# The drain after the last unit: the final group's z3, h1 and h2 layers split into a three-unit part and a one-unit part, with new PSUM bank assignments

A Trainium2 kernel in raw Bass, reviewed for correctness before it was run.

## The reference

~~~python
import numpy as np
import jax
import jax.numpy as jnp
def _softmax(x, axis=-1):
    return jax.nn.softmax(x, axis=axis)
def _gelu(x):
    return jax.nn.gelu(x, approximate=True)
def _silu(x):
    return jax.nn.silu(x)
def _sigmoid(x):
    return jax.nn.sigmoid(x)
def _layernorm(x, axis=-1, eps=1e-05):
    m = jnp.mean(x, axis=axis, keepdims=True)
    v = jnp.var(x, axis=axis, keepdims=True)
    return (x - m) / jnp.sqrt(v + eps)
def _scatter_add(tgt, idx, src, axis=0):
    return tgt.at[idx].add(src)
def _segment_sum(src, seg, n):
    return jax.ops.segment_sum(src, seg, n)
kernel_name = 'mk_dlrm_tower_d1_rec_r8_d8b130'
def setup_inputs(seed: int=0):
    np.random.seed(seed)
    _w = jnp.asarray
    def _rec_inputs():
        import jax
        import jax.numpy as jnp
        _tk = jax.random.key(seed)
        dense_ctx = jax.random.normal(jax.random.fold_in(_tk, 190), (1024, 16), jnp.float32)
        ids = jnp.stack([jax.random.randint(jax.random.fold_in(_tk, 200 + f), (1024,), 0, v, jnp.int32) for f, v in enumerate([125000, 1250, 1000, 1000, 1000, 125000, 12500, 1250, 1250, 1000, 125000, 12500, 125000, 1000, 12500, 1000, 1250, 1000, 125000, 1250, 1000, 1000, 1250, 1250])], axis=1)
        tbl_0 = 0.05 * jax.random.normal(jax.random.fold_in(_tk, 500 + 0), (125000, 16), jnp.float32)
        tbl_1 = 0.05 * jax.random.normal(jax.random.fold_in(_tk, 500 + 1), (1250, 16), jnp.float32)
        tbl_2 = 0.05 * jax.random.normal(jax.random.fold_in(_tk, 500 + 2), (1000, 16), jnp.float32)
        tbl_3 = 0.05 * jax.random.normal(jax.random.fold_in(_tk, 500 + 3), (1000, 16), jnp.float32)
        tbl_4 = 0.05 * jax.random.normal(jax.random.fold_in(_tk, 500 + 4), (1000, 16), jnp.float32)
        tbl_5 = 0.05 * jax.random.normal(jax.random.fold_in(_tk, 500 + 5), (125000, 16), jnp.float32)
        tbl_6 = 0.05 * jax.random.normal(jax.random.fold_in(_tk, 500 + 6), (12500, 16), jnp.float32)
        tbl_7 = 0.05 * jax.random.normal(jax.random.fold_in(_tk, 500 + 7), (1250, 16), jnp.float32)
        tbl_8 = 0.05 * jax.random.normal(jax.random.fold_in(_tk, 500 + 8), (1250, 16), jnp.float32)
        tbl_9 = 0.05 * jax.random.normal(jax.random.fold_in(_tk, 500 + 9), (1000, 16), jnp.float32)
        tbl_10 = 0.05 * jax.random.normal(jax.random.fold_in(_tk, 500 + 10), (125000, 16), jnp.float32)
        tbl_11 = 0.05 * jax.random.normal(jax.random.fold_in(_tk, 500 + 11), (12500, 16), jnp.float32)
        tbl_12 = 0.05 * jax.random.normal(jax.random.fold_in(_tk, 500 + 12), (125000, 16), jnp.float32)
        tbl_13 = 0.05 * jax.random.normal(jax.random.fold_in(_tk, 500 + 13), (1000, 16), jnp.float32)
        tbl_14 = 0.05 * jax.random.normal(jax.random.fold_in(_tk, 500 + 14), (12500, 16), jnp.float32)
        tbl_15 = 0.05 * jax.random.normal(jax.random.fold_in(_tk, 500 + 15), (1000, 16), jnp.float32)
        tbl_16 = 0.05 * jax.random.normal(jax.random.fold_in(_tk, 500 + 16), (1250, 16), jnp.float32)
        tbl_17 = 0.05 * jax.random.normal(jax.random.fold_in(_tk, 500 + 17), (1000, 16), jnp.float32)
        tbl_18 = 0.05 * jax.random.normal(jax.random.fold_in(_tk, 500 + 18), (125000, 16), jnp.float32)
        tbl_19 = 0.05 * jax.random.normal(jax.random.fold_in(_tk, 500 + 19), (1250, 16), jnp.float32)
        tbl_20 = 0.05 * jax.random.normal(jax.random.fold_in(_tk, 500 + 20), (1000, 16), jnp.float32)
        tbl_21 = 0.05 * jax.random.normal(jax.random.fold_in(_tk, 500 + 21), (1000, 16), jnp.float32)
        tbl_22 = 0.05 * jax.random.normal(jax.random.fold_in(_tk, 500 + 22), (1250, 16), jnp.float32)
        tbl_23 = 0.05 * jax.random.normal(jax.random.fold_in(_tk, 500 + 23), (1250, 16), jnp.float32)
        _rk = jax.random.fold_in(_tk, 7)
        W_top1 = 0.0693375 * jax.random.normal(jax.random.fold_in(_tk, 801), (208, 512), jnp.float32)
        W_top2 = 0.0441942 * jax.random.normal(jax.random.fold_in(_tk, 802), (512, 256), jnp.float32)
        W_top3 = 0.0625 * jax.random.normal(jax.random.fold_in(_tk, 803), (256, 1), jnp.float32)
        b_top1 = jnp.zeros((512,), jnp.float32)
        b_top2 = jnp.zeros((256,), jnp.float32)
        return (dense_ctx, ids, tbl_0, tbl_1, tbl_2, tbl_3, tbl_4, tbl_5, tbl_6, tbl_7, tbl_8, tbl_9, tbl_10, tbl_11, tbl_12, tbl_13, tbl_14, tbl_15, tbl_16, tbl_17, tbl_18, tbl_19, tbl_20, tbl_21, tbl_22, tbl_23, W_top1, b_top1, W_top2, b_top2, W_top3)
    dense_ctx, ids, tbl_0, tbl_1, tbl_2, tbl_3, tbl_4, tbl_5, tbl_6, tbl_7, tbl_8, tbl_9, tbl_10, tbl_11, tbl_12, tbl_13, tbl_14, tbl_15, tbl_16, tbl_17, tbl_18, tbl_19, tbl_20, tbl_21, tbl_22, tbl_23, W_top1, b_top1, W_top2, b_top2, W_top3 = _rec_inputs()
    def _L0_rec_setup():
        import jax, jax.numpy as jnp
        import numpy as np
        B, F, D = (512, 24, 16)
        LAYER_SIZES = [64, 64, 64]
        def _cin_forward(X0, Ws):
            F_ = X0.shape[1]
            Xk = X0
            outs = []
            for W in Ws:
                H_prev = Xk.shape[1]
                Wr = W.reshape(F_, H_prev, W.shape[1])
                Xk = jnp.einsum('bfd,bhd,fho->bod', X0, Xk, Wr)
                outs.append(Xk.sum(axis=2))
            return jnp.concatenate(outs, axis=1)
        key = jax.random.key(seed)
        k0, k1, k2, k3 = jax.random.split(key, 4)
        X0 = jax.random.normal(k0, (B, F, D), dtype=jnp.float32)
        prev = F
        Ws = []
        for k, h in zip((k1, k2, k3), LAYER_SIZES):
            Ws.append(jax.random.normal(k, (prev * F, h), dtype=jnp.float32) * 0.01)
            prev = h
        return {'X0': X0, 'W0': Ws[0], 'W1': Ws[1], 'W2': Ws[2]}
    _L0_rec_all = _L0_rec_setup()
    _L0_rec_in = {k: v for k, v in _L0_rec_all.items() if k in ('W0', 'W1', 'W2')}
    del _L0_rec_all
    return {'dense_ctx': dense_ctx, 'ids': ids, 'tbl_0': tbl_0, 'tbl_1': tbl_1, 'tbl_2': tbl_2, 'tbl_3': tbl_3, 'tbl_4': tbl_4, 'tbl_5': tbl_5, 'tbl_6': tbl_6, 'tbl_7': tbl_7, 'tbl_8': tbl_8, 'tbl_9': tbl_9, 'tbl_10': tbl_10, 'tbl_11': tbl_11, 'tbl_12': tbl_12, 'tbl_13': tbl_13, 'tbl_14': tbl_14, 'tbl_15': tbl_15, 'tbl_16': tbl_16, 'tbl_17': tbl_17, 'tbl_18': tbl_18, 'tbl_19': tbl_19, 'tbl_20': tbl_20, 'tbl_21': tbl_21, 'tbl_22': tbl_22, 'tbl_23': tbl_23, 'W_top1': W_top1, 'b_top1': b_top1, 'W_top2': W_top2, 'b_top2': b_top2, 'W_top3': W_top3, 'L0_rec_W0': _L0_rec_in['W0'], 'L0_rec_W1': _L0_rec_in['W1'], 'L0_rec_W2': _L0_rec_in['W2']}
def reference(dense_ctx, ids, tbl_0, tbl_1, tbl_2, tbl_3, tbl_4, tbl_5, tbl_6, tbl_7, tbl_8, tbl_9, tbl_10, tbl_11, tbl_12, tbl_13, tbl_14, tbl_15, tbl_16, tbl_17, tbl_18, tbl_19, tbl_20, tbl_21, tbl_22, tbl_23, W_top1, b_top1, W_top2, b_top2, W_top3, L0_rec_W0, L0_rec_W1, L0_rec_W2):
    import jax
    import jax.numpy as jnp
    def _L0_rec_ref(X0, W0, W1, W2):
        import jax, jax.numpy as jnp
        import numpy as np
        B, F, D = (512, 24, 16)
        LAYER_SIZES = [64, 64, 64]
        def _cin_forward(X0, Ws):
            F_ = X0.shape[1]
            Xk = X0
            outs = []
            for W in Ws:
                H_prev = Xk.shape[1]
                Wr = W.reshape(F_, H_prev, W.shape[1])
                Xk = jnp.einsum('bfd,bhd,fho->bod', X0, Xk, Wr)
                outs.append(Xk.sum(axis=2))
            return jnp.concatenate(outs, axis=1)
        return _cin_forward(X0, (W0, W1, W2))
    e = jnp.stack([tbl_0[ids[:, 0]], tbl_1[ids[:, 1]], tbl_2[ids[:, 2]], tbl_3[ids[:, 3]], tbl_4[ids[:, 4]], tbl_5[ids[:, 5]], tbl_6[ids[:, 6]], tbl_7[ids[:, 7]], tbl_8[ids[:, 8]], tbl_9[ids[:, 9]], tbl_10[ids[:, 10]], tbl_11[ids[:, 11]], tbl_12[ids[:, 12]], tbl_13[ids[:, 13]], tbl_14[ids[:, 14]], tbl_15[ids[:, 15]], tbl_16[ids[:, 16]], tbl_17[ids[:, 17]], tbl_18[ids[:, 18]], tbl_19[ids[:, 19]], tbl_20[ids[:, 20]], tbl_21[ids[:, 21]], tbl_22[ids[:, 22]], tbl_23[ids[:, 23]]], axis=1)
    z = _L0_rec_ref(e, L0_rec_W0, L0_rec_W1, L0_rec_W2)
    z = z.reshape(z.shape[0], -1)
    h = jnp.concatenate([z, dense_ctx], axis=1)
    h = jnp.maximum(h @ W_top1 + b_top1, 0.0)
    h = jnp.maximum(h @ W_top2 + b_top2, 0.0)
    y = h @ W_top3
    return y
_drawn_inputs = setup_inputs
def setup_inputs(seed=0):
    import zlib
    import numpy as np
    out = dict(_drawn_inputs(seed))
    spreads = {'b_top1': (0.0, 0.1), 'b_top2': (0.0, 0.1)}
    factors = {'tbl_0': 8.0,
     'tbl_1': 8.0,
     'tbl_2': 8.0,
     'tbl_3': 8.0,
     'tbl_4': 8.0,
     'tbl_5': 8.0,
     'tbl_6': 8.0,
     'tbl_7': 8.0,
     'tbl_8': 8.0,
     'tbl_9': 8.0,
     'tbl_10': 8.0,
     'tbl_11': 8.0,
     'tbl_12': 8.0,
     'tbl_13': 8.0,
     'tbl_14': 8.0,
     'tbl_15': 8.0,
     'tbl_16': 8.0,
     'tbl_17': 8.0,
     'tbl_18': 8.0,
     'tbl_19': 8.0,
     'tbl_20': 8.0,
     'tbl_21': 8.0,
     'tbl_22': 8.0,
     'tbl_23': 8.0,
     'L0_rec_W0': 8.0,
     'L0_rec_W1': 8.0,
     'L0_rec_W2': 8.0}
    for name, (base, spread) in spreads.items():
        noise = np.random.default_rng([zlib.crc32(name.encode()), seed]).standard_normal(out[name].shape)
        drawn = base * np.exp(spread * noise) if base else spread * noise
        out[name] = jnp.asarray(drawn.astype(out[name].dtype))
    for name, factor in factors.items():
        out[name] = (out[name] * factor).astype(out[name].dtype)
    return out
~~~

## The kernel before

This version passed the check below.

~~~python
from contextlib import ExitStack
import concourse.bass as bass
from concourse import mybir
F32 = mybir.dt.float32
ALU = mybir.AluOpType
ACT = mybir.ActivationFunctionType
AX = mybir.AxisListType
BATCH, F, D, H, DENSE = 1024, 24, 16, 64, 16
M1, M2 = 512, 256
TILE_ROWS = 128
TILES = BATCH // TILE_ROWS
UNITS = 2 * TILES
W = 4
GROUPS = UNITS // W
ROWS_U = TILE_ROWS // 2
COLS = ROWS_U * D
HALF = COLS // 2
RB = 8
PAUSE = 768
KB = HALF // 128
FR, HR = 8, 16
NI, NJ = F // FR, H // HR
NP2 = NI * NJ
J3 = F // 2 + 1
ROWS_Q = KB * RB
GQ = W * ROWS_Q
GROWS = 2 * GQ
QUARTERS = 4
ZR = 5
AS = 3
WARM = (40, 16, 16, 4)
BURST = 3
PER_SLOT = NI + NP2
def x1_at(u):
    return NP2 // 2 if u < 2 else 0
def made_x1(u, i):
    return i + 1 if u == 0 else NI + PER_SLOT * (u - 1) + x1_at(u - 1) + i + 1
def made_x2(u, n):
    return NI + PER_SLOT * u + (NI if u + 1 < UNITS and n >= x1_at(u) else 0) + n + 1
def made_b(u, j):
    return j + 1 if u == 0 else NJ + u
def uses(u):
    return u // 2 + 1
def cin_tower(nc, dense_t, ids, tables, w0a, w0b, w1, w2, wt1, bt1, wt2, bt2, wt3, ident, mask, pick, out):
    x0_dram = nc.dram_tensor("x0_scratch", [TILES, F, 2 * COLS], F32, kind="Internal").ap()
    ctx = ExitStack()
    with ctx:
        def sb(name, shape, dt=F32):
            return ctx.enter_context(nc.sbuf_tensor(name, shape, dt))
        def bank(name, banks=1):
            return ctx.enter_context(nc.psum_tensor(name, [128, 512 * banks], F32))
        def sem(name):
            return ctx.enter_context(nc.semaphore(name))
        ids_sb = sb("ids_sb", [128, TILES * F], mybir.dt.int32)
        id_sb = sb("id_sb", [128, 128])
        mask_sb = sb("mask_sb", [128, RB])
        pick_sb = sb("pick_sb", [128, NJ, 128])
        first_sb = sb("first_sb", [128, RB])
        pause_sb = sb("pause_sb", [128, PAUSE])
        w0_sb = sb("w0_sb", [128, NI, H])
        w0m_sb = sb("w0m_sb", [128, NI, H])
        w0s_sb = sb("w0s_sb", [128, NI, H])
        w1_sb = sb("w1_sb", [128, NI, NJ, H])
        w2_sb = sb("w2_sb", [128, F // 2, H])
        wt1a_sb = sb("wt1a_sb", [H + DENSE, M1])
        wt1b_sb = sb("wt1b_sb", [2 * H, M1])
        wt2_sb = sb("wt2_sb", [128, M1 // 128, M2])
        wt3_sb = sb("wt3_sb", [128, M2 // 128])
        bt1_sb = sb("bt1_sb", [128, M1 // 128])
        bt2_sb = sb("bt2_sb", [128, M2 // 128])
        x0_rows = [sb(f"x0_rows{p}", [128, F * D]) for p in range(2)]
        x0_quarters = [sb(f"x0_quarters{e}", [128, COLS // QUARTERS]) for e in range(2)]
        A = [[sb(f"A{a}{i}", [128, COLS]) for i in range(NI)] for a in range(AS)]
        C = [[sb(f"C{e}{i}", [128, COLS]) for i in range(NI)] for e in range(2)]
        B_sb = [sb(f"B_sb{k}", [128, COLS]) for k in range(NJ - 1)]
        Z = [sb(f"Z{r}", [128, COLS]) for r in range(ZR)]
        x1_sb = [sb(f"x1_sb{e}", [128, HALF]) for e in range(2)]
        x2_sb = sb("x2_sb", [128, HALF])
        x2_rows = sb("x2_rows", [128, KB, 128])
        x0_diag = [sb(f"x0_diag{e}", [128, 2 * KB, 2 * J3, RB]) for e in range(2)]
        G = sb("G", [128, J3, GROWS])
        z1_q = sb("z1_q", [128, BATCH // 2])
        dense_y = sb("dense_y", [2 * DENSE + 1, BATCH])
        dense_sb, y_sb = dense_y[0:DENSE, :], dense_y[2 * DENSE:2 * DENSE + 1, :]
        z1_dense = sb("z1_dense", [H + DENSE, GROWS])
        z23 = sb("z23", [128, GROWS])
        h1 = [sb(f"h1_{m}", [128, GROWS]) for m in range(M1 // 128)]
        h2 = [sb(f"h2_{m}", [128, GROWS]) for m in range(M2 // 128)]
        ps_b = [bank(f"ps_b{e}", 2) for e in range(2)]
        ps_x2, ps_x1, ps_tower = bank("ps_x2"), bank("ps_x1"), bank("ps_tower")
        ps_turn = bank("ps_turn")
        ids_in = sem("ids_in")
        gathered_part = [sem(f"gathered_part{i}") for i in range(NI)]
        gathered = [sem(f"gathered{p}") for p in range(2)]
        part_stored = [sem(f"part_stored{i}") for i in range(NI)]
        x0_stored = [sem(f"x0_stored{p}") for p in range(2)]
        ident_in, mask_in, pick_in, w0_in, w1_in, tower_in = (sem(n) for n in (
            "ident_in", "mask_in", "pick_in", "w0_in", "w1_in", "tower_in"))
        A_in = [[sem(f"A_in{a}{i}") for i in range(NI)] for a in range(AS)]
        C_in = [[sem(f"C_in{e}{i}") for i in range(NI - 1)] for e in range(2)]
        c2_in = sem("c2_in")
        b_in = [sem(f"b_in{k}") for k in range(NJ - 1)]
        quarters_in = [sem(f"quarters_in{e}") for e in range(2)]
        y_stored = sem("y_stored")
        paused = sem("paused")
        z_used, b_made, x2_turned, x0_turned, g_summed = (sem(n) for n in (
            "z_used", "b_made", "x2_turned", "x0_turned", "g_summed"))
        z3_summed, h1_summed, h2_summed, y_summed = (sem(n) for n in (
            "z3_summed", "h1_summed", "h2_summed", "y_summed"))
        c_copied, b_copied = sem("c_copied"), sem("b_copied")
        x1_copied, x2_copied, x2r_copied, diag_ready, g_copied = (sem(n) for n in (
            "x1_copied", "x2_copied", "x2r_copied", "diag_ready", "g_copied"))
        z12_ready, z3_ready, h1_ready, h2_ready, y_ready = (sem(n) for n in (
            "z12_ready", "z3_ready", "h1_ready", "h2_ready", "y_ready"))
        z_ready, z1_ready, w0_ready, diag_fixed = (sem(n) for n in ("z_ready", "z1_ready", "w0_ready", "diag_fixed"))
        def after(engine, semaphore, count):
            if count > 0:
                engine.wait_ge(semaphore, count)
        def wait_stored(engine, t):
            if t == 0:
                for i in range(NI):
                    engine.wait_ge(part_stored[i], 16)
            else:
                engine.wait_ge(x0_stored[t % 2], 16 * ((t + 1) // 2))
        block = ctx.enter_context(nc.Block())
        @block.gpsimd
        def _(pool):
            pool.wait_ge(ids_in, 16)
            def gather(t, f, landed):
                pool.indirect_dma_start(
                    out=x0_rows[t % 2][:, f * D:(f + 1) * D], out_offset=None, in_=tables[f],
                    in_offset=bass.IndirectOffsetOnAxis(ap=ids_sb[:, t * F + f:t * F + f + 1], axis=0),
                ).then_inc(landed, 16)
            for f in range(F):
                gather(0, f, gathered_part[f // FR])
            pool.wait_ge(part_stored[NI - 1], 16)
            for t in range(1, TILES):
                if t >= 2:
                    wait_stored(pool, t - 2)
                for f in range(F):
                    if f % BURST == 0:
                        pool.memset(pause_sb[:, :], 0.0).then_inc(paused, 1)
                        pool.wait_ge(paused, (F * (t - 1) + f) // BURST + 1)
                    after(pool, z_ready, PER_SLOT * (2 * t - 5) + 2 * PER_SLOT * f // F)
                    gather(t, f, gathered[t % 2])
        @block.sync
        def _(sp):
            sp.dma_start(ids_sb[:, :], ids).then_inc(ids_in, 16)
            sp.dma_start(id_sb[:, :], ident).then_inc(ident_in, 16)
            sp.dma_start(mask_sb[:, :], mask).then_inc(mask_in, 16)
            sp.dma_start(w0_sb[:, :, :], w0a).then_inc(w0_in, 16)
            sp.dma_start(w0m_sb[:, :, :], w0b).then_inc(w0_in, 16)
            sp.dma_start(pick_sb[:, :, :], pick).then_inc(pick_in, 16)
            sp.dma_start(w1_sb[:, :, :, :], w1).then_inc(w1_in, 16)
            def store_rows(t, fs, stored):
                v = x0_dram[t:t + 1, fs, :].rearrange("t f (b d) -> (t b) f d", d=D)
                src = x0_rows[t % 2][:, D * fs.start:D * fs.stop].rearrange("p (f d) -> p f d", d=D)
                sp.dma_start(v, src).then_inc(stored, 16)
            def store_tile(t):
                sp.wait_ge(gathered[t % 2], 16 * F * ((t + 1) // 2))
                store_rows(t, slice(0, F), x0_stored[t % 2])
            def rows_of(u, at, n):
                e = u % 2
                return x0_dram[u // 2:u // 2 + 1, at:at + n, COLS * e:COLS * (e + 1)]
            def load_a(u, i):
                sp.dma_start(A[u % AS][i][:, :], rows_of(u, FR * i, FR).to_broadcast([HR, FR, COLS]))\
                    .then_inc(A_in[u % AS][i], 16)
            def load_c(u, i):
                src = rows_of(u, FR * i, HR).rearrange("t f c -> (t f) c").unsqueeze(1)
                sp.dma_start(C[u % 2][i][:, :], src.to_broadcast([HR, FR, COLS])).then_inc(C_in[u % 2][i], 16)
            def load_c2_half(i):
                half = C[0][NI - 1][64:128, :] if i == 0 else C[0][NI - 1][0:64, :]
                src = rows_of(0, FR * i, FR).rearrange("t f c -> (t f) c").unsqueeze(1)
                sp.dma_start(half, src.to_broadcast([FR, FR, COLS])).then_inc(c2_in, 16)
            def load_b(u, k):
                j = k + 1
                if k == 0:
                    sp.wait_ge(x1_copied, u + 1)
                if u > 1:
                    sp.wait_ge(b_copied, (NJ - 1) * (u - 2) + k + 1)
                for q in range(2):
                    src = x1_sb[u % 2][H * q + j:H * (q + 1):NJ, :].unsqueeze(1)
                    sp.dma_start(B_sb[k][:, HALF * q:HALF * (q + 1)], src.to_broadcast([HR, FR, HALF]))\
                        .then_inc(b_in[k], 16)
            def load_quarters(u):
                src = rows_of(u, 0, F).rearrange("t f (h c) -> (t f) h c", h=QUARTERS)
                sp.dma_start(x0_quarters[u % 2][0:QUARTERS * F, :], src).then_inc(quarters_in[u % 2], 16)
            for i in range(NI):
                sp.wait_ge(gathered_part[i], 16 * FR)
                store_rows(0, slice(FR * i, FR * (i + 1)), part_stored[i])
                sp.wait_ge(part_stored[i], 16)
                if i > 0:
                    load_c(0, i - 1)
                load_a(0, i)
                if i != 1:
                    load_c2_half(i)
            for i in range(NI):
                load_a(1, i)
            for i in range(NI - 1):
                load_c(1, i)
            load_quarters(0)
            load_quarters(1)
            for u in range(2, UNITS):
                if u == 2:
                    for k in range(NJ - 1):
                        load_b(u - 1, k)
                    store_tile(1)
                if u % 2 == 0:
                    wait_stored(sp, u // 2)
                sp.wait_ge(z_ready, made_x1(u - 2, NI - 1))
                for i in range(NI - 1):
                    load_c(u, i)
                for i in range(NI):
                    if u >= AS:
                        sp.wait_ge(z_ready, made_x2(u - AS, NP2 - NI + i))
                    load_a(u, i)
                if u > 2:
                    for k in range(NJ - 1):
                        load_b(u - 1, k)
                if u % 2 == 1 and u + 1 < UNITS:
                    store_tile((u + 1) // 2)
                sp.wait_ge(x0_turned, u - 1)
                load_quarters(u)
                if u == W - 1:
                    for dst, src in ((w2_sb[:, :, :], w2), (wt1a_sb[:, :], wt1[0]), (wt1b_sb[:, :], wt1[1]),
                                     (wt2_sb[:, :, :], wt2), (wt3_sb[:, :], wt3), (bt1_sb[:, :], bt1),
                                     (bt2_sb[:, :], bt2), (dense_sb[:, :], dense_t)):
                        sp.dma_start(dst, src).then_inc(tower_in, 16)
            for k in range(NJ - 1):
                load_b(UNITS - 1, k)
            sp.wait_ge(y_ready, GROUPS)
            sp.dma_start(out, y_sb[:, :]).then_inc(y_stored, 16)
            sp.wait_ge(y_stored, 16)
        @block.vector
        def _(dve):
            dve.wait_ge(mask_in, 16)
            for e in range(2):
                for k in range(2 * KB):
                    nc.vector.tensor_copy(x0_diag[e][:, k, F, :], mask_sb[:, :])
                last = nc.vector.memset(x0_diag[e][:, :, F + 1, :], 0.0)
                nc.vector.memset(x0_quarters[e][QUARTERS * F:128, :], 0.0)
            last.then_inc(diag_fixed, 1)
            dve.wait_ge(w0_in, 32)
            nc.vector.tensor_tensor(w0s_sb[:, :, :], w0_sb[:, :, :], w0m_sb[:, :, :], ALU.add)\
                .then_inc(w0_ready, 1)
            def cross1(u, i):
                s = made_x1(u, i) - 1
                dve.wait_ge(A_in[u % AS][i], 16 * (u // AS + 1))
                if i < NI - 1:
                    dve.wait_ge(C_in[u % 2][i], 16 * uses(u))
                elif u == 0:
                    dve.wait_ge(c2_in, 32)
                else:
                    dve.wait_ge(c_copied, 2 * u)
                after(dve, z_used, s - ZR + 1)
                nc.vector.tensor_tensor(Z[s % ZR][:, :], A[u % AS][i][:, :], C[u % 2][i][:, :], ALU.mult).then_inc(z_ready, 1)
            def cross2(u, n):
                s, j, i = made_x2(u, n) - 1, n // NI, n % NI
                if i == 0:
                    if u == 0 or j == 0:
                        dve.wait_ge(b_made, made_b(u, j))
                    else:
                        dve.wait_ge(b_copied, (NJ - 1) * (u - 1) + j)
                after(dve, z_used, s - ZR + 1)
                nc.vector.tensor_tensor(Z[s % ZR][:, :], A[u % AS][i][:, :], ps_b[j % 2][:, :], ALU.mult)\
                    .then_inc(z_ready, 1)
            def sum_x1(u):
                dve.wait_ge(x1_copied, u + 1)
                nc.vector.tensor_reduce(
                    z1_q[:, u * ROWS_Q:(u + 1) * ROWS_Q],
                    x1_sb[u % 2][:, :].rearrange("p (b d) -> p b d", d=D), AX.X, ALU.add)\
                    .then_inc(z1_ready, 1)
            for i in range(NI):
                cross1(0, i)
            sum_x1(0)
            for u in range(UNITS):
                for n in range(NP2):
                    if n == x1_at(u) and u + 1 < UNITS:
                        for i in range(NI):
                            cross1(u + 1, i)
                    cross2(u, n)
                    if n == x1_at(u) + 4 and u + 1 < UNITS:
                        sum_x1(u + 1)
        def mm(out, lhsT, rhs, start=True, stop=True):
            return nc.tensor.matmul(out, lhsT, rhs, start=start, stop=stop)
        @block.tensor
        def _(pe):
            def keep_warm(n):
                for _ in range(n):
                    nc.tensor.transpose(ps_tower[:, 0:128], id_sb[:, :], id_sb[:, :])
            def cross1(u, i):
                s = made_x1(u, i) - 1
                if i == 0:
                    after(pe, x1_copied, u)
                pe.wait_ge(z_ready, s + 1)
                for q in range(2):
                    m = mm(ps_x1[H * q:H * (q + 1), :], w0s_sb[:, i, :], Z[s % ZR][:, HALF * q:HALF * (q + 1)],
                           i == 0, i == NI - 1)
                m.then_inc(z_used, 1)
            def make_b(u, j):
                if j == 0:
                    pe.wait_ge(x1_copied, u + 1)
                if j >= 2:
                    pe.wait_ge(z_ready, made_x2(u, NI * (j - 2) + NI - 1))
                elif u > 0:
                    pe.wait_ge(z_ready, made_x2(u - 1, NI * (j + 2) + NI - 1))
                for q in range(2):
                    m = mm(ps_b[j % 2][:, HALF * q:HALF * (q + 1)], pick_sb[H * q:H * (q + 1), j, :],
                           x1_sb[u % 2][H * q:H * (q + 1), :])
                m.then_inc(b_made, 1)
            def cross2(u, n):
                s, j, i = made_x2(u, n) - 1, n // NI, n % NI
                if n == 0:
                    after(pe, x2_copied, u)
                pe.wait_ge(z_ready, s + 1)
                for q in range(2):
                    m = mm(ps_x2[H * q:H * (q + 1), :], w1_sb[:, i, j, :], Z[s % ZR][:, HALF * q:HALF * (q + 1)],
                           n == 0, n == NP2 - 1)
                m.then_inc(z_used, 1)
            def turn_x2(u):
                pe.wait_ge(x2_copied, u + 1)
                pe.wait_ge(diag_ready, u + 1)
                for k in range(KB):
                    last = nc.tensor.transpose(ps_turn[:, 128 * k:128 * (k + 1)],
                                               x2_sb[:, 128 * k:128 * (k + 1)], id_sb[:, :])
                last.then_inc(x2_turned, 1)
            def turn_x0(u):
                pe.wait_ge(quarters_in[u % 2], 16 * uses(u))
                after(pe, g_copied, 2 * u)
                for k in range(2):
                    last = nc.tensor.transpose(ps_turn[:, 128 * k:128 * (k + 1)],
                                               x0_quarters[u % 2][:, 128 * k:128 * (k + 1)], id_sb[:, :])
                last.then_inc(x0_turned, 1)
            def sum_g(u, q):
                if q == 0:
                    pe.wait_ge(x2r_copied, u + 1)
                else:
                    pe.wait_ge(g_copied, 2 * u + 1)
                for k in range(KB):
                    for par in range(2):
                        last = mm(ps_turn[H * par:H * (par + 1), J3 * RB * k:J3 * RB * (k + 1)],
                                  x2_rows[:, k, H * q:H * (q + 1)],
                                  x0_diag[u % 2][:, KB * q + k, par:2 * J3:2, :])
                last.then_inc(g_summed, 1)
            def sum_z3(g, js=range(F // 2)):
                if js[0] == 0:
                    pe.wait_ge(g_copied, 2 * W * (g + 1))
                    after(pe, y_ready, g)
                for j in js:
                    for q in range(2):
                        last = mm(ps_tower[H * (1 - q):H * (2 - q), 0:GQ], w2_sb[:, j, :],
                                  G[:, j, GQ * q:GQ * (q + 1)], j == 0, j == F // 2 - 1)
                if js[-1] == F // 2 - 1:
                    last.then_inc(z3_summed, 1)
            def sum_h1(g, m, banks=(ps_tower,)):
                if m == 0:
                    pe.wait_ge(z12_ready, 4 * (g + 1))
                    pe.wait_ge(z3_ready, 2 * (g + 1))
                if m >= len(banks):
                    pe.wait_ge(h1_ready, M1 // 128 * g + m + 1 - len(banks))
                ps = banks[m % len(banks)]
                for k, (weights, rows) in enumerate(((wt1a_sb, z1_dense), (wt1b_sb, z23))):
                    for e in range(2):
                        at = 128 * m + 64 * e
                        last = mm(ps[64 * e:64 * (e + 1), 0:GROWS], weights[:, at:at + 64], rows[:, :], k == 0, k == 1)
                last.then_inc(h1_summed, 1)
            def sum_h2(g, m, banks=(ps_tower,)):
                pe.wait_ge(h1_ready, M1 // 128 * (g + 1))
                if m >= len(banks):
                    pe.wait_ge(h2_ready, M2 // 128 * g + m + 1 - len(banks))
                for k in range(M1 // 128):
                    for e in range(2):
                        at = 128 * m + 64 * e
                        last = mm(banks[m % len(banks)][64 * e:64 * (e + 1), 0:GROWS], wt2_sb[:, k, at:at + 64],
                                  h1[k][:, :], k == 0, k == M1 // 128 - 1)
                last.then_inc(h2_summed, 1)
            def sum_y(g):
                pe.wait_ge(h2_ready, M2 // 128 * (g + 1))
                for k in range(M2 // 128):
                    last = mm(ps_tower[0:1, 0:GROWS], wt3_sb[:, k:k + 1], h2[k][:, :], k == 0, k == M2 // 128 - 1)
                last.then_inc(y_summed, 1)
            def tower(g, w, n):
                if w == 0 and n in (8, 9, 10):
                    at = 4 * (n - 8)
                    sum_z3(g, range(at, at + F // 6))
                if w == 1 and n in (1, 5, 8):
                    sum_h1(g, (1, 5, 8).index(n))
                if (w, n) == (2, 1):
                    sum_h1(g, 3)
                if (w, n) == (2, 8):
                    sum_h2(g, 0)
                if (w, n) == (3, 1):
                    sum_h2(g, 1)
                if (w, n) == (3, 8):
                    sum_y(g)
            def slot(u):
                g, w = u // W, u % W
                if u == W:
                    pe.wait_ge(tower_in, 16 * 8)
                for n in range(NP2):
                    if n == x1_at(u) and u + 1 < UNITS:
                        for i in range(NI):
                            cross1(u + 1, i)
                    if n == 0 and u > 1:
                        turn_x2(u - 1)
                    cross2(u, n)
                    if n == 0 and u == 1:
                        turn_x2(u - 1)
                    if n in (2, 5) and u == 0:
                        make_b(u, n // NI + 2)
                    if u > 0 and n in (2, 4):
                        sum_g(u - 1, n // 2 - 1)
                    if n == 7:
                        turn_x0(u)
                        if u + 1 < UNITS:
                            make_b(u + 1, 0)
                    if g > 0:
                        tower(g - 1, w, n)
            pe.wait_ge(ident_in, 16)
            pe.wait_ge(part_stored[1], 16)
            keep_warm(WARM[0])
            pe.wait_ge(w0_ready, 1)
            for i in range(NI):
                cross1(0, i)
                keep_warm(WARM[1 + i])
            pe.wait_ge(pick_in, 16)
            make_b(0, 0)
            make_b(0, 1)
            pe.wait_ge(w1_in, 16)
            pe.wait_ge(diag_fixed, 1)
            for u in range(UNITS):
                slot(u)
            turn_x2(UNITS - 1)
            for q in range(2):
                sum_g(UNITS - 1, q)
            sum_z3(GROUPS - 1)
            for m in range(M1 // 128):
                sum_h1(GROUPS - 1, m, (ps_tower, ps_x1))
            for m in range(M2 // 128):
                sum_h2(GROUPS - 1, m, (ps_tower, ps_x1))
            sum_y(GROUPS - 1)
        @block.scalar
        def _(act):
            def copy_x1(u):
                act.wait_ge(z_used, made_x1(u, NI - 1))
                if u >= 2:
                    act.wait_ge(b_made, made_b(u - 2, NJ - 1))
                    act.wait_ge(z1_ready, u - 1)
                nc.scalar.copy(x1_sb[u % 2][:, :], ps_x1[:, :]).then_inc(x1_copied, 1)
            def copy_c(u):
                for i in range(NI - 1):
                    act.wait_ge(C_in[u % 2][i], 16 * uses(u))
                if u >= 2:
                    act.wait_ge(z_ready, made_x1(u - 2, NI - 1))
                c = C[u % 2]
                nc.scalar.copy(c[NI - 1][0:64, :], c[1][64:128, :]).then_inc(c_copied, 1)
                nc.scalar.copy(c[NI - 1][64:128, :], c[0][0:64, :]).then_inc(c_copied, 1)
            def copy_b(u, k):
                act.wait_ge(b_in[k], 32 * u)
                if k > 0:
                    act.wait_ge(z_ready, made_x2(u, NI * k - 1))
                else:
                    act.wait_ge(z_ready, made_x2(u - 1, NP2 - 1))
                nc.scalar.copy(ps_b[(k + 1) % 2][:, :], B_sb[k][:, :]).then_inc(b_copied, 1)
            def copy_x2(u):
                act.wait_ge(z_used, made_x2(u, NP2 - 1))
                after(act, x2_turned, u)
                nc.scalar.copy(x2_sb[:, :], ps_x2[:, :]).then_inc(x2_copied, 1)
            def copy_x2_rows(u):
                act.wait_ge(x2_turned, u + 1)
                after(act, g_summed, 2 * u)
                nc.scalar.copy(x2_rows[:, :, :].rearrange("p k n -> p (k n)"), ps_turn[:, :])\
                    .then_inc(x2r_copied, 1)
            def spread_x0(u):
                act.wait_ge(x0_turned, u + 1)
                after(act, g_summed, 2 * (u - 1))
                for b in range(RB):
                    last = nc.scalar.activation(
                        x0_diag[u % 2][:, :, 0:F, b].rearrange("p (h k) f -> p k h f", k=2),
                        ps_turn[:, 0:256].rearrange("p (k f h) -> p k h f", k=2, h=QUARTERS)[:, :, :, 0:F],
                        ACT.Copy, scale=mask_sb[:, b:b + 1])
                last.then_inc(diag_ready, 1)
            def copy_g(u, q):
                g, w = u // W, u % W
                act.wait_ge(g_summed, 2 * u + q + 1)
                if w == 0 and q == 0:
                    after(act, z3_summed, g)
                    after(act, z12_ready, 4 * g)
                at = GQ * q + ROWS_Q * w
                nc.scalar.copy(
                    G[:, :, at:at + ROWS_Q].rearrange("p j (k b) -> p k j b", b=RB),
                    ps_turn[:, 0:KB * J3 * RB].rearrange("p (k j b) -> p k j b", k=KB, j=J3))\
                    .then_inc(g_copied, 1)
            def copy_z12(g):
                act.wait_ge(z1_ready, W * (g + 1))
                act.wait_ge(g_copied, 2 * W * (g + 1))
                after(act, h1_summed, M1 // 128 * g)
                for q in range(2):
                    nc.scalar.copy(z1_dense[0:H, GQ * q:GQ * (q + 1)],
                                   z1_q[H * q:H * (q + 1), GQ * g:GQ * (g + 1)]).then_inc(z12_ready, 1)
                nc.scalar.copy(z1_dense[H:H + DENSE, :], dense_sb[:, GROWS * g:GROWS * (g + 1)])\
                    .then_inc(z12_ready, 1)
                nc.scalar.copy(z23[0:H, :], G[0:H, J3 - 1, :]).then_inc(z12_ready, 1)
            def copy_z3(g):
                act.wait_ge(z3_summed, g + 1)
                for q in range(2):
                    nc.scalar.copy(z23[H:2 * H, GQ * q:GQ * (q + 1)], ps_tower[H * (1 - q):H * (2 - q), 0:GQ])\
                        .then_inc(z3_ready, 1)
            def relu_h1(g, m, banks=(ps_tower,)):
                act.wait_ge(h1_summed, M1 // 128 * g + m + 1)
                if m == 0:
                    after(act, h2_summed, M2 // 128 * g)
                nc.scalar.activation(h1[m][:, :], banks[m % len(banks)][:, 0:GROWS], ACT.Relu, bias=bt1_sb[:, m:m + 1])\
                    .then_inc(h1_ready, 1)
            def relu_h2(g, m, banks=(ps_tower,)):
                act.wait_ge(h2_summed, M2 // 128 * g + m + 1)
                if m == 0:
                    after(act, y_summed, g)
                nc.scalar.activation(h2[m][:, :], banks[m % len(banks)][:, 0:GROWS], ACT.Relu, bias=bt2_sb[:, m:m + 1])\
                    .then_inc(h2_ready, 1)
            def copy_y(g):
                act.wait_ge(y_summed, g + 1)
                nc.scalar.copy(y_sb[:, GROWS * g:GROWS * (g + 1)], ps_tower[0:1, 0:GROWS]).then_inc(y_ready, 1)
            def slot(u):
                g, w = u // W, u % W
                if u == W:
                    act.wait_ge(tower_in, 16 * 8)
                towers = g > 0
                if u > 0:
                    copy_x2(u - 1)
                if 2 <= u < UNITS - 1:
                    copy_x1(u + 1)
                if u > 0:
                    copy_x2_rows(u - 1)
                    copy_b(u, 1)
                if towers and w == 1:
                    relu_h1(g - 1, 0)
                if towers and w == 2:
                    relu_h1(g - 1, 3)
                if towers and w == 3:
                    relu_h2(g - 1, 1)
                if u > 0:
                    copy_g(u - 1, 0)
                    copy_b(u, 2)
                    copy_g(u - 1, 1)
                if u == 1:
                    copy_c(2)
                if u < 2:
                    copy_x1(u + 1)
                elif u + 2 < UNITS:
                    copy_c(u + 2)
                if towers and w == 0:
                    copy_z12(g - 1)
                if towers and w == 1:
                    relu_h1(g - 1, 1)
                spread_x0(u)
                if towers and w == 0:
                    copy_z3(g - 1)
                if towers and w == 1:
                    relu_h1(g - 1, 2)
                if towers and w == 2:
                    relu_h2(g - 1, 0)
                if towers and w == 3:
                    copy_y(g - 1)
                if u + 1 < UNITS:
                    copy_b(u + 1, 0)
                if u == 1:
                    copy_c(3)
            act.wait_ge(mask_in, 16)
            nc.scalar.copy(first_sb[:, :], mask_sb[:, :])
            copy_x1(0)
            copy_c(1)
            for u in range(UNITS):
                slot(u)
            copy_x2(UNITS - 1)
            copy_x2_rows(UNITS - 1)
            for q in range(2):
                copy_g(UNITS - 1, q)
            copy_z12(GROUPS - 1)
            copy_z3(GROUPS - 1)
            for m in range(M1 // 128):
                relu_h1(GROUPS - 1, m, (ps_tower, ps_x1))
            for m in range(M2 // 128):
                relu_h2(GROUPS - 1, m, (ps_tower, ps_x1))
            copy_y(GROUPS - 1)
def kernel(**inputs):
    import numpy as np
    import concourse.bacc as bacc
    from concourse import mybir as mb
    from concourse.bass_utils import run_bass_kernel_spmd
    a = {k: np.asarray(v) for k, v in inputs.items()}
    w0 = a["L0_rec_W0"].reshape(F, F, H)
    w0a = np.zeros((HR, FR, NI, H), w0.dtype)
    w0b = np.zeros((HR, FR, NI, H), w0.dtype)
    for i in range(NI):
        for g in range(HR):
            w0a[g, :, i] = w0[FR * i:FR * (i + 1), (FR * i + g) % F]
            if g >= FR:
                w0b[g, :, i] = w0[(FR * i + g) % F, FR * i:FR * (i + 1)]
    w1 = a["L0_rec_W1"].reshape(NI, FR, HR, NJ, H).transpose(2, 1, 0, 3, 4)
    w2 = a["L0_rec_W2"].reshape(F // 2, 128, H).transpose(1, 0, 2)
    wt1 = a["W_top1"]
    pick = np.tile(np.repeat(np.eye(H, dtype=np.float32).reshape(H, HR, NJ).transpose(0, 2, 1), FR, axis=2), (2, 1, 1))
    arrays = {
        "dense_t": a["dense_ctx"].reshape(GROUPS, W, 2, ROWS_Q, DENSE).transpose(4, 0, 2, 1, 3).reshape(DENSE, BATCH),
        "ids": a["ids"].reshape(TILES, 128, F).transpose(1, 0, 2).reshape(128, TILES * F),
        "w0a": w0a.reshape(128, NI, H),
        "w0b": w0b.reshape(128, NI, H),
        "w1": w1.reshape(128, NI, NJ, H),
        "w2": w2,
        "wt1_z1_dense": np.concatenate([wt1[0:H], wt1[3 * H:]], axis=0),
        "wt1_z2_z3": wt1[H:3 * H],
        "bt1": a["b_top1"].reshape(M1 // 128, 128).transpose(1, 0),
        "wt2": a["W_top2"].reshape(M1 // 128, 128, M2).transpose(1, 0, 2),
        "bt2": a["b_top2"].reshape(M2 // 128, 128).transpose(1, 0),
        "wt3": a["W_top3"].reshape(M2 // 128, 128).transpose(1, 0),
        "ident": np.eye(128, dtype=np.float32),
        "mask": np.repeat(np.eye(RB, dtype=np.float32), 128 // RB, axis=0),
        "pick": pick,
    }
    for f in range(F):
        arrays[f"tbl_{f}"] = a[f"tbl_{f}"]
    nc = bacc.Bacc("TRN2", target_bir_lowering=False, num_devices=1)
    arrays = {k: np.ascontiguousarray(v) for k, v in arrays.items()}
    ap = {k: nc.dram_tensor(k, v.shape, mb.dt.from_np(v.dtype), kind="ExternalInput").ap()
          for k, v in arrays.items()}
    out = nc.dram_tensor("y", (1, BATCH), F32, kind="ExternalOutput").ap()
    cin_tower(nc, ap["dense_t"], ap["ids"], [ap[f"tbl_{f}"] for f in range(F)], ap["w0a"], ap["w0b"],
              ap["w1"], ap["w2"], (ap["wt1_z1_dense"], ap["wt1_z2_z3"]), ap["bt1"], ap["wt2"], ap["bt2"],
              ap["wt3"], ap["ident"], ap["mask"], ap["pick"], out)
    y = run_bass_kernel_spmd(nc, [arrays], core_ids=[0]).results[0]["y"]
    return y.reshape(GROUPS, 2, W, ROWS_Q).transpose(0, 2, 1, 3).reshape(BATCH, 1)
~~~

## The change

The change shortens the serial tail after unit 15. Rows of the last group that come from its first three units (96 of every 128 columns) have their z3 summed early, while unit 15 is still being turned; the last 32 columns follow as a second part. Each of the four h1 blocks gets its own bank in the idle `ps_b` tensors, h2 uses `ps_x2` and `ps_turn`, and the second half of the last `sum_g` goes to `ps_x1`, so the tensor engine seldom has to wait for an evacuation.

~~~diff
--- before.py
+++ after.py
@@ -112,8 +112,16 @@
             "x1_copied", "x2_copied", "x2r_copied", "diag_ready", "g_copied"))
         z12_ready, z3_ready, h1_ready, h2_ready, y_ready = (sem(n) for n in (
             "z12_ready", "z3_ready", "h1_ready", "h2_ready", "y_ready"))
         z_ready, z1_ready, w0_ready, diag_fixed = (sem(n) for n in ("z_ready", "z1_ready", "w0_ready", "diag_fixed"))
+        PARTS = ((0, GQ - ROWS_Q), (GQ - ROWS_Q, GQ))
+        def of_part(rows, part):
+            a, b = PARTS[part]
+            return rows.rearrange("p (q c) -> p q c", q=2)[:, :, a:b]
+        def h1_bank(m):
+            return ps_b[m // 2][:, 512 * (m % 2):512 * (m % 2) + GROWS]
+        def h2_bank(m):
+            return (ps_x2, ps_turn)[m]
         def after(engine, semaphore, count):
             if count > 0:
                 engine.wait_ge(semaphore, count)
         def wait_stored(engine, t):
@@ -330,16 +338,16 @@
                 for k in range(2):
                     last = nc.tensor.transpose(ps_turn[:, 128 * k:128 * (k + 1)],
                                                x0_quarters[u % 2][:, 128 * k:128 * (k + 1)], id_sb[:, :])
                 last.then_inc(x0_turned, 1)
-            def sum_g(u, q):
+            def sum_g(u, q, bank=ps_turn):
                 if q == 0:
                     pe.wait_ge(x2r_copied, u + 1)
-                else:
+                elif bank is ps_turn:
                     pe.wait_ge(g_copied, 2 * u + 1)
                 for k in range(KB):
                     for par in range(2):
-                        last = mm(ps_turn[H * par:H * (par + 1), J3 * RB * k:J3 * RB * (k + 1)],
+                        last = mm(bank[H * par:H * (par + 1), J3 * RB * k:J3 * RB * (k + 1)],
                                   x2_rows[:, k, H * q:H * (q + 1)],
                                   x0_diag[u % 2][:, KB * q + k, par:2 * J3:2, :])
                 last.then_inc(g_summed, 1)
             def sum_z3(g, js=range(F // 2)):
@@ -373,13 +381,45 @@
                         at = 128 * m + 64 * e
                         last = mm(banks[m % len(banks)][64 * e:64 * (e + 1), 0:GROWS], wt2_sb[:, k, at:at + 64],
                                   h1[k][:, :], k == 0, k == M1 // 128 - 1)
                 last.then_inc(h2_summed, 1)
-            def sum_y(g):
-                pe.wait_ge(h2_ready, M2 // 128 * (g + 1))
+            def sum_y(g, parts=M2 // 128):
+                pe.wait_ge(h2_ready, M2 // 128 * g + parts)
                 for k in range(M2 // 128):
                     last = mm(ps_tower[0:1, 0:GROWS], wt3_sb[:, k:k + 1], h2[k][:, :], k == 0, k == M2 // 128 - 1)
                 last.then_inc(y_summed, 1)
+            def last_z3(part, bank, js):
+                g, (a, b) = GROUPS - 1, PARTS[part]
+                if js[0] == 0:
+                    pe.wait_ge(g_copied, 2 * (W * g + b // ROWS_Q))
+                    after(pe, y_ready, g)
+                for j in js:
+                    for q in range(2):
+                        last = mm(bank[H * (1 - q):H * (2 - q), a:b], w2_sb[:, j, :],
+                                  G[:, j, GQ * q + a:GQ * q + b], j == 0, j == F // 2 - 1)
+                if js[-1] == F // 2 - 1:
+                    last.then_inc(z3_summed, 1)
+            def last_h1(part, m, bank):
+                g = GROUPS - 1
+                if m == 0:
+                    pe.wait_ge(z12_ready, 4 * g + 4 + part)
+                    pe.wait_ge(z3_ready, 2 * (g + part + 1))
+                for k, (weights, rows) in enumerate(((wt1a_sb, z1_dense), (wt1b_sb, z23))):
+                    for e in range(2):
+                        at = 128 * m + 64 * e
+                        last = mm(of_part(bank[64 * e:64 * (e + 1), 0:GROWS], part), weights[:, at:at + 64],
+                                  of_part(rows[:, :], part), k == 0, k == 1)
+                last.then_inc(h1_summed, 1)
+            def last_h2(part, m, bank):
+                g = GROUPS - 1
+                for k in range(M1 // 128):
+                    if m == 0:
+                        pe.wait_ge(h1_ready, M1 // 128 * (g + part) + k + 1)
+                    for e in range(2):
+                        at = 128 * m + 64 * e
+                        last = mm(of_part(bank[64 * e:64 * (e + 1), 0:GROWS], part), wt2_sb[:, k, at:at + 64],
+                                  of_part(h1[k][:, :], part), k == 0, k == M1 // 128 - 1)
+                last.then_inc(h2_summed, 1)
             def tower(g, w, n):
                 if w == 0 and n in (8, 9, 10):
                     at = 4 * (n - 8)
                     sum_z3(g, range(at, at + F // 6))
@@ -429,17 +469,24 @@
             pe.wait_ge(w1_in, 16)
             pe.wait_ge(diag_fixed, 1)
             for u in range(UNITS):
                 slot(u)
+            last_z3(0, ps_tower, range(F // 4))
             turn_x2(UNITS - 1)
-            for q in range(2):
-                sum_g(UNITS - 1, q)
-            sum_z3(GROUPS - 1)
+            last_z3(0, ps_tower, range(F // 4, F // 2))
+            sum_g(UNITS - 1, 0)
+            sum_g(UNITS - 1, 1, ps_x1)
+            last_h1(0, 0, h1_bank(0))
+            last_z3(1, ps_tower, range(F // 2))
+            for m in range(1, M1 // 128):
+                last_h1(0, m, h1_bank(m))
             for m in range(M1 // 128):
-                sum_h1(GROUPS - 1, m, (ps_tower, ps_x1))
-            for m in range(M2 // 128):
-                sum_h2(GROUPS - 1, m, (ps_tower, ps_x1))
-            sum_y(GROUPS - 1)
+                last_h1(1, m, h1_bank(m))
+            pe.wait_ge(g_copied, 2 * UNITS)
+            for part in range(2):
+                for m in range(M2 // 128):
+                    last_h2(part, m, h2_bank(m))
+            sum_y(GROUPS - 1, 2 * M2 // 128)
         @block.scalar
         def _(act):
             def copy_x1(u):
                 act.wait_ge(z_used, made_x1(u, NI - 1))
@@ -479,18 +526,18 @@
                         x0_diag[u % 2][:, :, 0:F, b].rearrange("p (h k) f -> p k h f", k=2),
                         ps_turn[:, 0:256].rearrange("p (k f h) -> p k h f", k=2, h=QUARTERS)[:, :, :, 0:F],
                         ACT.Copy, scale=mask_sb[:, b:b + 1])
                 last.then_inc(diag_ready, 1)
-            def copy_g(u, q):
+            def copy_g(u, q, bank=ps_turn):
                 g, w = u // W, u % W
                 act.wait_ge(g_summed, 2 * u + q + 1)
                 if w == 0 and q == 0:
                     after(act, z3_summed, g)
                     after(act, z12_ready, 4 * g)
                 at = GQ * q + ROWS_Q * w
                 nc.scalar.copy(
                     G[:, :, at:at + ROWS_Q].rearrange("p j (k b) -> p k j b", b=RB),
-                    ps_turn[:, 0:KB * J3 * RB].rearrange("p (k j b) -> p k j b", k=KB, j=J3))\
+                    bank[:, 0:KB * J3 * RB].rearrange("p (k j b) -> p k j b", k=KB, j=J3))\
                     .then_inc(g_copied, 1)
             def copy_z12(g):
                 act.wait_ge(z1_ready, W * (g + 1))
                 act.wait_ge(g_copied, 2 * W * (g + 1))
@@ -517,8 +564,40 @@
                 if m == 0:
                     after(act, y_summed, g)
                 nc.scalar.activation(h2[m][:, :], banks[m % len(banks)][:, 0:GROWS], ACT.Relu, bias=bt2_sb[:, m:m + 1])\
                     .then_inc(h2_ready, 1)
+            def last_z1():
+                g = GROUPS - 1
+                act.wait_ge(z1_ready, UNITS)
+                act.wait_ge(h1_summed, M1 // 128 * g)
+                for q in range(2):
+                    nc.scalar.copy(z1_dense[0:H, GQ * q:GQ * (q + 1)],
+                                   z1_q[H * q:H * (q + 1), GQ * g:GQ * (g + 1)]).then_inc(z12_ready, 1)
+                nc.scalar.copy(z1_dense[H:H + DENSE, :], dense_sb[:, GROWS * g:GROWS * (g + 1)])\
+                    .then_inc(z12_ready, 1)
+            def last_z2(part):
+                act.wait_ge(g_copied, 2 * (UNITS - 1 + part))
+                nc.scalar.copy(of_part(z23[0:H, :], part), of_part(G[0:H, J3 - 1, :], part)).then_inc(z12_ready, 1)
+            def last_copy_z3(part, bank):
+                a, b = PARTS[part]
+                act.wait_ge(z3_summed, GROUPS + part)
+                for q in range(2):
+                    nc.scalar.copy(z23[H:2 * H, GQ * q + a:GQ * q + b], bank[H * (1 - q):H * (2 - q), a:b])\
+                        .then_inc(z3_ready, 1)
+            def last_relu_h1(part, m):
+                g = GROUPS - 1
+                act.wait_ge(h1_summed, M1 // 128 * (g + part) + m + 1)
+                if part == 0 and m == 0:
+                    act.wait_ge(h2_summed, M2 // 128 * g)
+                nc.scalar.activation(of_part(h1[m][:, :], part), of_part(h1_bank(m), part), ACT.Relu,
+                                     bias=bt1_sb[:, m:m + 1]).then_inc(h1_ready, 1)
+            def last_relu_h2(part, m):
+                g = GROUPS - 1
+                act.wait_ge(h2_summed, M2 // 128 * (g + part) + m + 1)
+                if part == 0 and m == 0:
+                    act.wait_ge(y_summed, g)
+                nc.scalar.activation(of_part(h2[m][:, :], part), of_part(h2_bank(m)[:, 0:GROWS], part), ACT.Relu,
+                                     bias=bt2_sb[:, m:m + 1]).then_inc(h2_ready, 1)
             def copy_y(g):
                 act.wait_ge(y_summed, g + 1)
                 nc.scalar.copy(y_sb[:, GROWS * g:GROWS * (g + 1)], ps_tower[0:1, 0:GROWS]).then_inc(y_ready, 1)
             def slot(u):
@@ -571,18 +650,25 @@
             copy_x1(0)
             copy_c(1)
             for u in range(UNITS):
                 slot(u)
+            last_z1()
+            last_z2(0)
             copy_x2(UNITS - 1)
             copy_x2_rows(UNITS - 1)
-            for q in range(2):
-                copy_g(UNITS - 1, q)
-            copy_z12(GROUPS - 1)
-            copy_z3(GROUPS - 1)
+            last_copy_z3(0, ps_tower)
+            copy_g(UNITS - 1, 0)
+            copy_g(UNITS - 1, 1, ps_x1)
+            last_z2(1)
+            last_relu_h1(0, 0)
+            last_copy_z3(1, ps_tower)
+            for m in range(1, M1 // 128):
+                last_relu_h1(0, m)
             for m in range(M1 // 128):
-                relu_h1(GROUPS - 1, m, (ps_tower, ps_x1))
-            for m in range(M2 // 128):
-                relu_h2(GROUPS - 1, m, (ps_tower, ps_x1))
+                last_relu_h1(1, m)
+            for part in range(2):
+                for m in range(M2 // 128):
+                    last_relu_h2(part, m)
             copy_y(GROUPS - 1)
 def kernel(**inputs):
     import numpy as np
     import concourse.bacc as bacc
~~~

## The check

The check is the build for the chip, then a run in the instruction-level simulator with its race detector on. The run must end, and the outputs must be finite and agree with the reference within bounds. The ways it can end:

A. it passes
B. a data race: two accesses to the same memory (SBUF, PSUM or DRAM) that nothing orders, a PSUM bank conflict among them
C. a semaphore race: a wait that different increments can meet, or an increment or clear that is not ordered with a wait and can change what the wait sees
D. deadlock or hang: instructions wait on each other for ever, whether the build finds the cycle, the simulator stops, or the run times out
E. NaN or inf turns up in an output or on the way
F. wrong values: finite, but they differ from the reference by more than the check allows
G. a read of memory that was never written or still holds another tile's data, or an access out of bounds
H. the build refuses the kernel: no space, an operand or instruction that the hardware rules do not allow, or a check of the builder such as low-precision accumulation
I. the chip stops the program with an error

## The review, before the run

**Semaphore counts.** With g = 3, all of these match.
- `z3_summed` stands at 3, then 4 and 5; `last_copy_z3` waits for `GROUPS + part` = 4, 5.
- `z12_ready`: 12, plus 3 from `last_z1`, plus 1 per `last_z2`, gives 16 and 17; PE waits for `4 * g + 4 + part`.
- `z3_ready` reaches 8 and 10, against `2 * (g + part + 1)`.
- `h1_summed` and `h1_ready` run 12 to 16 to 20; `h2_summed` and `h2_ready` run 6 to 8 to 10.
- `sum_y(GROUPS - 1, 2 * M2 // 128)` waits for 6 + 4 = 10.
- `last_z3` waits for `g_copied` 30 and 32.
- Each semaphore keeps a single incrementing engine.

**Deadlock.** The PE order is z3(0), turn, z3(0), two `sum_g`, h1(0,0), z3(1), h1(0,1..3), h1(1,·), h2. The ACT order is z1, z2(0), x2, rows, z3(0), two `copy_g`, z2(1), relu(0,0), z3(1), the remaining relus. Walking the two lists together finds no cycle.

**Bank takeover.**
- `ps_b`: PE has waited on `z_ready` for `cross2(15, 11)`, so DVE has finished reading it.
- `ps_x1`: `make_b(15, 0)` waited for `x1_copied` 16.
- `ps_x2`: `turn_x2(15)` waited for `x2_copied` 16.
- `ps_turn`: `pe.wait_ge(g_copied, 2 * UNITS)` covers it.
- `ps_tower`: `last_z3(1)` follows `last_h1(0, 0)`, whose `z3_ready` wait of 8 means part 0 has been copied out. `sum_y` follows the wait for 10.

**SBUF.** `copy_g(15, ·)` writes columns 96:128 and 224:256 of `G`, while `last_z3(0)` reads 0:96 and 128:224. The parts of `z23`, `h1` and `h2` are likewise byte-disjoint. Reuse from group 2 is guarded by `h1_summed` 12, `h2_summed` 6 and `y_summed` 3.

**Accumulation bits.** Part 1's `k == 0` start clears the bits of the whole bank, but part 0's sum is already complete and its data stays. `sum_g` already relied on this with eight starts in one bank, four on each pair of quadrants. The e = 0 and e = 1 groups use different quadrants.

**Shapes.** In `last_h1` and `last_h2` the moving operands are `[K, 2, 96]` or `[K, 2, 32]` with outputs to match, all within one bank. Every address read has been written.

**Least trusted: PE writes part 1 into the bank from which ACT still reads part 0.** The columns differ, but bank and quadrants are the same. The Trainium skill's PSUM page says two engines on one bank × quadrant collide even at disjoint columns, and asks for a guard by bank.

In `last_h1` every wait sits under `if m == 0`. `last_h1(1, 0)` waits for `z3_ready` 10, which `last_copy_z3(1)` raises. On ACT that comes after `last_relu_h1(0, 0)`, so bank 0 is ordered.

`last_relu_h1(0, 1)`, `(0, 2)` and `(0, 3)` come after that copy. PE can therefore run `last_h1(1, 1)` into `h1_bank(1)`, columns 96:128 and 224:256, with no edge from ACT's read of columns 0:96 and 128:224 in the same bank. Blocks 2 and 3 have the same gap. The replaced `sum_h1` had `pe.wait_ge(h1_ready, ...)` for exactly this; the new one has none.

h2 repeats it. `last_h2(1, 0)` waits for `h1_ready` 17 to 20. Those increments all precede `last_relu_h2(0, 0)` on ACT, so PE may write `ps_x2` during that read. `last_h2(1, 1)` has no wait at all against `last_relu_h2(0, 1)` on `ps_turn`.

Durations may keep these apart: three 192-column fp32 blocks precede the h1 part-1 writes. That is luck rather than order. A detector that compares bytes only, or only actual overlap in time, would pass it. One that follows ordering by bank reports a conflict. The missing guard would be `h1_ready >= 4 * g + m + 1`, and `h2_ready >= 2 * g + m + 1` for h2, before each part-1 block.

Numerics: the same products and the same k order, so no drift.

Chances: A 33, B 58, C 1, D 2, E 1, F 1, G 1, H 2, I 1.

Forecast: B

## The result

The version failed with a data race.

~~~text
PsumBankConflict: PSUM bank conflict (core 0): PE WRITE(ps_b0) and the earlier Activation READ(ps_b0) both use PSUM bank 1, partitions 0-31, and nothing orders them: the earlier instruction is Activation instruction #334 and engine PE is only synchronized with Activation instructions through #333. Two engines may not access one 2048-byte PSUM bank within the same 32-partition quadrant at the same time, reads included and whether or not their bytes overlap (here partitions 0-127 on Activation and 0-63 on PE): the bank is one single-ported RAM per partition and the hardware does not arbitrate. On trn2 the NEFF runs to completion and NRT reports TRAINIUM_NC_ERROR_TYPE_PSUM_COLLISION (NRT_EXEC_COMPLETED_WITH_ERR, code 1004), a colliding read can return corrupted data and a colliding Activation or DVE write is mostly dropped; measured for every pairing of a PE write, an Activation read or write and a DVE read or write in one block, clean across quadrants and across banks. Order the two with a semaphore wait, or put them on different banks. (neuron-cc's scheduler fences such pairs, in a pass concourse does not run; Tile serializes the accesses to each PSUM bank.)
Prior Instruction I-4315 : ACT Activation wait:S[h1_summed]>=14 out=[dt.float32@h1_1_set:[[256, 128], [128, 2], [1, 96]]] in=[dt.float32@ps_b0_set+512:[[1024, 128], [128, 2], [1, 96]], dt.float32@bt1_sb_set+1:[[4, 128], [1, 1]], 1, 0] func=ActivationFunctionType.Relu  update:S[h1_ready]++1
Current Instruction I-3569 :  PE Matmult out=[dt.float32@ps_b0_set+608:[[1024, 64], [128, 2], [1, 32]]] in=[dt.float32@z1_dense_set+96:[[256, 80], [128, 2], [1, 32]], dt.float32@wt1a_sb_set+128:[[512, 80], [1, 64]]] start_tensor_calc=True stop_tensor_calc=False tile_size=(128, 64) tile_position=(0, 0) 
~~~

## The repair

A later version passed the same check. Against the failing version:

~~~diff
--- before.py
+++ after.py
@@ -403,6 +403,8 @@
                 if m == 0:
                     pe.wait_ge(z12_ready, 4 * g + 4 + part)
                     pe.wait_ge(z3_ready, 2 * (g + part + 1))
+                if part == 1:
+                    pe.wait_ge(h1_ready, M1 // 128 * g + m + 1)
                 for k, (weights, rows) in enumerate(((wt1a_sb, z1_dense), (wt1b_sb, z23))):
                     for e in range(2):
                         at = 128 * m + 64 * e
@@ -411,6 +413,8 @@
                 last.then_inc(h1_summed, 1)
             def last_h2(part, m, bank):
                 g = GROUPS - 1
+                if part == 1:
+                    pe.wait_ge(h2_ready, M2 // 128 * g + m + 1)
                 for k in range(M1 // 128):
                     if m == 0:
                         pe.wait_ge(h1_ready, M1 // 128 * (g + part) + k + 1)
~~~

## Which parts matter

Each of these was run through the same check:

- only the part of the repair at lines 406 to 406 (from `for k, (weights, rows) in enumerate(((wt1a_sb, z1_dense), (wt1b_sb, z2`) of the failing version: failed with a data race ("PsumBankConflict: PSUM bank conflict (core 0): Activation READ(ps_x2) and the earlier PE WRITE(ps_x2) both use PSUM bank 4, partitions 0-31, and nothing orders them: the earlier instruction is PE instruction #1219 and engine Activation is only synchronized with PE instructions through #1208. Two engines may not access one 2048-byte PSUM bank within the same 32-partition quadrant at the same time, reads included and whether or not their bytes overlap (here partitions 0-63 on PE and 0-127 on Activation): the bank is one single-ported RAM per partition and ")
- only the part of the repair at lines 414 to 414 (from `for k in range(M1 // 128):`) of the failing version: failed with a data race, as before

## Why

**What was reported.** The earlier instruction is an Activation that waits for `S[h1_summed]>=14`, reads `ps_b0_set+512` in two runs of 96 columns, and writes `h1_1`. In `last_relu_h1` the wait is `M1 // 128 * (g + part) + m + 1`. With g = 3, part 0 and m = 1 this is 4·3 + 1 + 1 = 14, so it is `last_relu_h1(0, 1)`.

The later instruction is a PE matmul that writes `ps_b0_set+608` in two runs of 32 columns, from `wt1a_sb_set+128`. The output offset is 512 + 96, the start of part 1 in `h1_bank(1)`. The weight column `128 * m + 64 * e` = 128 gives m = 1, e = 0. It is the first matmul of `last_h1(1, 1)`.

**Why nothing orders them.** In `last_h1` both waits stand under `if m == 0:`. In the h1 blocks PE therefore learns nothing new of ACT after the waits of `last_h1(1, 0)`, where `z3_ready` must reach 2·(3+1+1) = 10. The second copy of `last_copy_z3(1, ps_tower)` raises it to 10. On ACT the very next instruction is `last_relu_h1(0, 1)`. This fits "only synchronized with Activation instructions through #333", with #334 being the relu. It also explains why m = 0 is not the block reported: `last_relu_h1(0, 0)` comes before that copy.

The two accesses touch different columns, 0:96 and 128:224 against 96:128 and 224:256. They share one bank and the two quadrants of partitions 0–63, and that is what the check judges.

**The same gap in h2.** `last_h2` waits only for `h1_ready`, and only for m = 0. For part 1 these waits are 17 to 20, all raised by ACT before `last_relu_h2(0, 0)`. PE can thus write part 1 of `ps_x2` before or during ACT's read of part 0.

The run with only the h1 wait reports exactly this bank, with the PE write as the earlier access. Its numbers fit. `last_relu_h2(0, 0)` waits for the end of `last_h2(0, 0)`, and each `last_h2` holds 8 matmuls. If #1208 ends that block, #1209–#1216 are `last_h2(0, 1)`, and #1219 is the third matmul of `last_h2(1, 0)`: k = 1, e = 0, partitions 0–63.

**The repair.** For part 1, `pe.wait_ge(h1_ready, M1 // 128 * g + m + 1)` waits for 13 + m, which `last_relu_h1(0, m)` raises. `pe.wait_ge(h2_ready, M2 // 128 * g + m + 1)` waits for 7 + m, which `last_relu_h2(0, m)` raises. Each part-1 write now comes after the part-0 read of the same bank. This is a real order of the two accesses, so it cures the fault rather than hiding it. No cycle arises: every relu awaited, and all that precedes it on ACT, needs only PE work that stands earlier in PE order.

Both halves are needed. With only the h1 wait the check fails at `ps_x2`. With only the h2 wait it fails as before. At m = 0 the h1 wait adds no order that the `z3_ready` wait lacked.

**Not settled.** Each message printed names one conflict; h1 blocks 2 and 3 and the `ps_turn` block of h2 do not appear in any of them. The code shows the same missing edge there (not run). The messages say that nothing orders the pairs; they do not say whether the accesses would overlap in time on a chip.

## On a chip

It can do harm on a chip whenever the two accesses overlap in time. The Trainium skill's page on PSUM says that a PE write and a ScalarE read in one bank and quadrant raise `PSUM_COLLISION`, even at disjoint columns, that the run ends with status 1004, and that the colliding read mostly returns wrong data. Whether these instructions would in fact overlap is shown by nothing here.

## The review in hindsight

The review forecast B and named the reported pair: `last_h1(1, 1)` writing `h1_bank(1)` against the part-0 relu. The deciding step was to stop treating disjoint columns as enough, and to ask, bank by bank, which ACT instruction PE's last wait covers. It found that `z3_ready` 10 covers `last_relu_h1(0, 0)` but not `(0, 1)`, which is where the tool's #333 and #334 part.

It also found the h2 gap, which the run with half the repair then confirmed, and its two suggested waits are those of the repair, value for value.

One point was put too narrowly. For h2 it said "PE may write `ps_x2` during that read". The run reports the PE write as the earlier access: PE need wait only for `h1_ready` 17 to start part 1, while ACT still has three h1 relus to issue before it reads part 0.

## What to carry to other kernels

When a PSUM result is split into parts that share a bank and quadrants and are read one at a time, disjoint columns do not separate the engines: before the second part is written, wait for the reader of the first part of that same bank. When a rewritten helper puts its waits under a first-trip condition such as `if m == 0`, find for each later trip the last instruction of the other engine that the waits so far cover, and compare it with the one that uses the bank. After finding one such pair, check the next layer built by the same pattern: here a fix of the first layer alone still failed in the second.
